# A change to a kernel

A Trainium2 kernel in raw Bass. Each change is traced through the code before it is run; then its result is given, and at the end why.

## The inputs

The reference program's inputs, by name, type and shape:

~~~text
x: float32 [2, 1024, 256]
ctx_1024: float32 [2, 77, 256]
L0_xattn_w_q: float32 [256, 256]
L0_xattn_w_k: float32 [256, 256]
L0_xattn_w_v: float32 [256, 256]
L0_xattn_w_o: float32 [256, 256]
L0_ffn_gate_w: float32 [8, 256]
L0_ffn_w1: float32 [8, 256, 256]
L0_ffn_w2: float32 [8, 256, 256]
L0_ffn_w3: float32 [8, 256, 256]
L0_ffn_sw1: float32 [256, 256]
L0_ffn_sw2: float32 [256, 256]
L0_ffn_sw3: float32 [256, 256]
L0_ffn_expert_bias: float32 [8]
~~~

## The kernel

This version passes the check below. Parts that the changes do not touch are left out, as marked.

~~~python
import numpy as np
import concourse.bass as bass
from concourse import mybir
F32 = mybir.dt.float32
F32R = mybir.dt.float32r
BF16 = mybir.dt.bfloat16
I32 = mybir.dt.int32
U32 = mybir.dt.uint32
ALU = mybir.AluOpType
ACT = mybir.ActivationFunctionType
AXX = mybir.AxisListType.X
P = 128
BATCH, SEQ, DIM = 2, 1024, 256
KEYS, HEADS = 77, 16
HD = DIM // HEADS
TOKENS = BATCH * SEQ
TILES = TOKENS // P
TILES_PER_BATCH = SEQ // P
KT = DIM // P
EXPERTS, TOPK = 8, 2
EPS = 1e-5
BANK = 512
HEADS_PER_BANK = 4
BANK_COLS = HEADS_PER_BANK * KEYS
HALF_COLS = HEADS * KEYS // 2
CHUNKS = -(-HEADS * KEYS // P)
PCOLS = CHUNKS * P
VHEADS = 3
VN = CHUNKS * VHEADS
HV = HD + 1
UP = 2 * DIM
EW = KT * UP + KT * DIM
PAD_TILES = 3
REGION = TOKENS + PAD_TILES * P
ROW = DIM + 3
ID_EVEN, SCORE, ID_ODD = DIM, DIM + 1, DIM + 2
RESULTS = TOPK * TOKENS
TILES_B = TOPK * TOKENS // P + EXPERTS - 1
SPLIT_STEPS = 12
SPLIT = EXPERTS * EW // SPLIT_STEPS
SUM_BUFS = 4
LIST_BUFS = 4
FIRST, LAST = -2, TILES + 1
ROUTE_LINKS, ROUTE_SCORES = 10, 8
LAST_ROUTE_MASK = 8
TABLE_TILES = 13
def head_base(c):
    return min(P * c // KEYS, HEADS - VHEADS)
def need(eng, semaphore, value):
    if not isinstance(value, int) or value > 0:
        eng.wait_ge(semaphore, value)
def live(known, shift):
    return known is None or 0 <= known + shift < TILES
def splitting(known):
    return known is None or 2 <= known < 2 + SPLIT_STEPS
def run_phase_a(eng, step):
    for i in range(FIRST, 4):
        step(i, i % 2, i, 0)
    for batch, (lo, hi) in enumerate(((4, TILES_PER_BATCH), (TILES_PER_BATCH, TILES - 2))):
        with eng.Fori(lo // 2, hi // 2) as turn:
            for par in range(2):
                step(turn * 2 + par, par, None, batch)
    for i in range(TILES - 2, LAST):
        step(i, i % 2, i, 1)
# ... lines 65 to 68 left out
        for buf in range(LIST_BUFS):
# ... lines 70 to 72 left out
def cols(n, width=DIM):
    return bass.ds(n * width, width)
def v3(t, a):
    return t.rearrange("p (a b) -> p a b", a=a)
def layer_kernel(nc, x, ctxt, wqt, wkt, wvt, wot, gatet, bias, wffn, out):
    def sb(name, n, dt=F32):
        return nc.alloc_sbuf_tensor(name, [P, n], dt)
    lists = nc.dram_tensor("lists", [EXPERTS * REGION + P, ROW], F32, kind="Internal").ap()
    value_rows = nc.dram_tensor("value_rows", [BATCH, HEADS * KEYS, HD], F32, kind="Internal").ap()
    results = nc.dram_tensor("results", [RESULTS + 2 * P, DIM], F32, kind="Internal").ap()
    resid = sb("resid", TILES * DIM)
    wq, wk, wv, wo = (sb(n, KT * DIM) for n in ("wq", "wk", "wv", "wo"))
# ... lines 85 to 87 left out
    bias_b = sb("bias_b", EXPERTS)
# ... lines 89 to 103 left out
    minus_half, silu_table = sb("minus_half", 1), sb("silu_table", 1)
    iota_e = sb("iota_e", EXPERTS)
# ... lines 106 to 109 left out
    ids = sb("ids", TILES * TOPK, I32)
    stats1, mv1, ve1, rstd1 = sb("stats1", 6), sb("mv1", 2), sb("ve1", 1), sb("rstd1", 1)
    stats2, mv2, ve2, rstd2 = sb("stats2", 6), sb("mv2", 2), sb("ve2", 1), sb("rstd2", 1)
# ... lines 113 to 118 left out
    attn, attn_t = sb("attn", DIM), sb("attn_t", DIM)
    xn2 = sb("xn2", 2 * (DIM + 1))
    x2_hi, x2_lo = sb("x2_hi", 2 * DIM, F32R), sb("x2_lo", 2 * DIM, F32R)
    act_s, silu_s, hid = sb("act_s", DIM), sb("silu_s", DIM), sb("hid", 2 * DIM)
    h_hi, h_lo = sb("h_hi", DIM, F32R), sb("h_lo", DIM, F32R)
    th8, score, ranked, top8 = (sb(n, EXPERTS) for n in ("th8", "score", "ranked", "top8"))
    top8_i = sb("top8_i", EXPERTS, U32)
    chosen_f = sb("chosen_f", TOPK)
    picked = sb("picked", TOPK * EXPERTS)
    mask_bf, mask_sum = sb("mask_bf", EXPERTS, BF16), sb("mask_sum", EXPERTS, BF16)
    onehot, picked_r = sb("onehot", 2 * TOPK * EXPERTS), sb("picked_r", TOPK * EXPERTS)
    scores2, ranks2 = sb("scores2", TILES * TOPK), sb("ranks2", TOPK)
    dest_f, dest = sb("dest_f", TOPK), sb("dest", 2 * TOPK, I32)
    row_space = sb("row_space", LIST_BUFS * ROW)
    scaled = list_rows = row_space
    v_raw = row_space[0:KEYS, 0:BATCH * DIM]
    v_rows = row_space[:, BATCH * DIM:BATCH * DIM + BATCH * CHUNKS * HD]
    counts, counts_i = sb("counts", EXPERTS), sb("counts_i", EXPERTS, I32)
# ... lines 137 to 143 left out
    psum = nc.alloc_psum_tensor("psum", [P, 8 * BANK], F32)
    bank = [psum[:, n * BANK:(n + 1) * BANK] for n in range(8)]
    o_b, q_b, t_b, h_b = bank[4:8]
# ... lines 147 to 149 left out
    s = {name: nc.alloc_semaphore(name) for name in (
# ... lines 151 to 159 left out
    split_in, scat = [s["split_in0"], s["split_in1"]], [s["scat0"], s["scat1"]]
    b_in, b_out = [s[f"b_in{n}"] for n in range(LIST_BUFS)], [s["b_out0"], s["b_out1"]]
    c_in = [s[f"c_in{n}"] for n in range(SUM_BUFS)]
    with nc.Block() as block:
# ... lines 164 to 221 left out
        def _(pool):
# ... lines 223 to 257 left out
            pool.iota(ids[:, :], pattern=[[P * TOPK, TILES], [1, TOPK]], base=0,
                      channel_multiplier=TOPK).then_inc(s["pads_done"], 1)
            def scatter(par):
                for k in range(TOPK):
                    n = par * TOPK + k
                    pool.indirect_dma_start(
                        lists, bass.IndirectOffsetOnAxis(ap=dest[:, n:n + 1], axis=0),
                        scaled[:, cols(n, ROW)], None).then_inc(scat[par], 16)
            def step(i, par, known, _):
                if live(known, -1):
                    pool.wait_ge(s["ln2_step"], 3 * i)
                    pool.tensor_tensor(rstd2[:, :], ve2[:, :], minus_half[:, :], ALU.pow).then_inc(s["pow2"], 1)
                if live(known, -3):
                    pool.wait_ge(s["scaled_done"], 3 * TOPK * (i - 2))
                    pool.wait_ge(s["dest_step"], 3 * (i - 2))
                if live(known, 2):
                    pool.wait_ge(s["ln1_step"], 3 * (i + 3))
                    pool.tensor_tensor(rstd1[:, :], ve1[:, :], minus_half[:, :], ALU.pow).then_inc(s["pow1"], 1)
                if live(known, -3):
                    if known == TILES + 1:
                        pool.wait_ge(s["pad_out"], 16 * (EXPERTS + 1))
                    scatter(1 - par)
                if known == -1:
                    pool.wait_ge(s["shared_hi"], 1)
                    pool.tensor_tensor(w_lo[:, cols(EXPERTS, EW)], w_stage[:, 0:EW],
                                       w_hi[:, cols(EXPERTS, EW)].bitcast(F32),
                                       ALU.subtract).then_inc(s["shared_lo"], 1)
                if splitting(known):
                    pool.wait_ge(s["split_hi"], i - 1)
                    pool.tensor_tensor(w_lo[:, cols(i - 2, SPLIT)], w_stage[:, cols(par, SPLIT)],
                                       w_hi[:, cols(i - 2, SPLIT)].bitcast(F32),
                                       ALU.subtract).then_inc(s["split_lo"], 1)
                if live(known, -2):
                    if known == 2:
                        pool.wait_ge(s["pads_done"], 6)
                    links = ROUTE_LINKS if known == TILES + 1 else ROUTE_SCORES
                    pool.wait_ge(s["route_step"], (i - 2) * ROUTE_LINKS + links)
                    need(pool, scat[par], (i - 2 - par) * 8 * TOPK)
                    for k in range(TOPK):
                        n = par * TOPK + k
                        a = n * ROW
                        score_k = scores2[:, cols((i - 2) * TOPK + k, 1)]
                        xs = xn2[:, cols(par, DIM + 1)]
                        pool.tensor_tensor(scaled[:, a:a + DIM], xs[:, 0:DIM],
                                           score_k.to_broadcast([P, DIM]), ALU.mult).then_inc(s["scaled_done"], 1)
                        pool.tensor_tensor(scaled[:, a + SCORE:a + SCORE + 1], xs[:, DIM:DIM + 1],
                                           score_k, ALU.mult).then_inc(s["scaled_done"], 1)
                        id_k = ids[:, cols((i - 2) * TOPK + k, 1)]
                        pool.tensor_copy(scaled[:, a + ID_EVEN:a + ID_ODD + 1:2].bitcast(I32),
                                         id_k.to_broadcast([P, 2])).then_inc(s["scaled_done"], 1)
            run_phase_a(pool, step)
            for i in (TILES + 1, TILES + 2):
                step(i, i % 2, i, 1)
            for j in range(TILES_B):
                par = j % 2
                pool.wait_ge(s["b_y"], j + 1)
                index = meta[:, 2 * j + par:2 * j + par + 1].bitcast(I32)
                pool.indirect_dma_start(
                    results, bass.IndirectOffsetOnAxis(ap=index, axis=0),
                    y_rows[:, cols(par)], None).then_inc(b_out[par], 16)
        @block.scalar
        def _(act):
# ... lines 320 to 338 left out
            def step(i, par, known, _):
                if live(known, -1):
                    act.wait_ge(s["ot_ps"], i)
                    act.activation(attn_t[:, :], q_b[:, 0:DIM], ACT.Copy).then_inc(s["ot_out"], 1)
                if live(known, 1):
                    act.wait_ge(s["t1_ps"], i + 2)
                    act.activation(xn_t[:, :], q_b[:, 0:DIM], ACT.Copy).then_inc(s["t1_out"], 1)
                if live(known, -2):
                    act.wait_ge(s["t2_ps"], i - 1)
                    act.activation(x2_hi[:, 0:DIM], t_b[:, 0:DIM], ACT.Copy).then_inc(s["x2_high"], 1)
                if live(known, 1):
                    act.wait_ge(s["q_ps"], i + 2)
                    act.activation(q_hi[:, :], q_b[:, 0:DIM], ACT.Copy).then_inc(s["q_high"], 1)
                if live(known, 0):
                    exponentials(i, 0)
                if live(known, -2):
                    act.wait_ge(s["h_ps"], i - 1)
                    need(act, s["silu_done"], i - 2)
                    act.activation(act_s[:, :], h_b[:, 0:DIM], ACT.Tanh, scale=0.5).then_inc(s["tanh_h"], 1)
                if live(known, 0):
                    exponentials(i, 1)
                if live(known, -2):
                    act.wait_ge(s["gate_ps"], i - 1)
                    act.activation(th8[:, :], t_b[:, 0:EXPERTS], ACT.Tanh, scale=0.5).then_inc(s["tanh_g"], 1)
                if live(known, 0):
                    for g in range(3):
                        act.wait_ge(s["pt_ps"], 3 * i + g + 1)
                        n = min(BANK, PCOLS - BANK * g)
                        act.activation(probs_t[:, BANK * g:BANK * g + n], bank[g][:, 0:n],
                                       ACT.Copy).then_inc(s["pt_out"], 1)
                if live(known, -2):
                    act.wait_ge(s["ht_ps"], i - 1)
                    act.activation(h_hi[:, :], t_b[:, 0:DIM], ACT.Copy).then_inc(s["h_high"], 1)
                if splitting(known):
                    act.wait_ge(split_in[par], (i - par) * 8)
                    act.activation(w_hi[:, cols(i - 2, SPLIT)], w_stage[:, cols(par, SPLIT)],
                                   ACT.Copy).then_inc(s["split_hi"], 1)
                if known == -1:
                    act.wait_ge(s["shared_in"], 16)
                    act.activation(w_hi[:, cols(EXPERTS, EW)], w_stage[:, 0:EW], ACT.Copy).then_inc(s["shared_hi"], 1)
            run_phase_a(act, step)
            act.wait_ge(s["t2_ps"], TILES)
            act.activation(x2_hi[:, 0:DIM], t_b[:, 0:DIM], ACT.Copy).then_inc(s["x2_high"], 1)
            act.wait_ge(s["gate_ps"], TILES)
            act.activation(th8[:, :], t_b[:, 0:EXPERTS], ACT.Tanh, scale=0.5).then_inc(s["tanh_g"], 1)
            act.wait_ge(s["h_ps"], TILES)
            act.wait_ge(s["silu_done"], TILES - 1)
            act.activation(act_s[:, :], h_b[:, 0:DIM], ACT.Tanh, scale=0.5).then_inc(s["tanh_h"], 1)
            act.wait_ge(s["ht_ps"], TILES)
            act.activation(h_hi[:, :], t_b[:, 0:DIM], ACT.Copy).then_inc(s["h_high"], 1)
            act.activation(silu_table[:, :], minus_half[:, :], ACT.Silu).then_inc(s["table_in"], 1)
            def x_high(j, par):
                act.wait_ge(s["b_t_ps"], j + 1)
                act.activation(x2_hi[:, cols(par)], q_b[:, 0:DIM], ACT.Copy).then_inc(s["b_x_high"], 1)
            def silu(j, par):
                act.wait_ge(s["b_h_ps"], j + 1)
                need(act, s["b_hid"], j)
                act.activation(act_s[:, :], hidden_b[par][:, 0:DIM], ACT.Silu).then_inc(s["b_silu"], 1)
            def step_b(j, buf, known):
                par = buf % 2
                act.wait_ge(s["b_ht_ps"], j + 1)
# ... lines 400 to 420 left out
        def _(dve):
            tt, stt, ts = dve.tensor_tensor, dve.scalar_tensor_tensor, dve.tensor_scalar
            def chain(semaphore, before):
                count = [0]
                def link(ins, until=True):
                    count[0] += 1
                    ins.then_inc(semaphore, 1)
                    if until:
                        dve.wait_ge(semaphore, before + count[0])
                return link
            def values(b):
                dve.wait_ge(s[f"v_in{b}"], 32)
                view = v3(vals[:, cols(b, VN * HV)], VN)
                rows = v3(v_rows[:, cols(b, CHUNKS * HD)], CHUNKS)
                for h in range(VHEADS):
                    tt(view[:, h::VHEADS, 0:HD], rows, val_mask[:, h::VHEADS].unsqueeze(2)
                       .to_broadcast([P, CHUNKS, HD]), ALU.mult).then_inc(s["v_done"], 1)
                dve.tensor_copy(view[:, :, HD:HV], val_mask[:, :].unsqueeze(2)).then_inc(s["v_done"], 1)
            def keys(b):
                for half in range(2):
                    for raw, part in ((k_raw_hi, k_hi), (k_raw_lo, k_lo)):
                        tt(v3(part[:, cols(b * 2 + half, BANK_COLS)], HEADS_PER_BANK),
                           raw[:, cols(half * BATCH + b, KEYS)].bitcast(F32).unsqueeze(1)
                           .to_broadcast([P, HEADS_PER_BANK, KEYS]),
                           head_mask[:, :].unsqueeze(2).to_broadcast([P, HEADS_PER_BANK, KEYS]),
                           ALU.mult).then_inc(s["k_masked"], 1)
            def less_max(g):
                tt(probs[:, cols(g, HALF_COLS)].rearrange("p (b h k) -> p b h k", b=2, k=KEYS),
                   score_view[:, 2 * g:2 * g + 2, :, :],
                   v3(row_max[:, cols(g, HEADS // 2)], 2).unsqueeze(3)
                   .to_broadcast([P, 2, HEADS_PER_BANK, KEYS]), ALU.subtract).then_inc(s["subbed"], 1)
            def step(i, par, known, _):
                if live(known, -3):
                    place = chain(s["dest_step"], (i - 3) * 3)
                    ranks = ranks2[:, :]
                    dve.wait_ge(s["rank_ps"], i - 2)
                    if known == TILES:
                        dve.tensor_copy(counts_i[:, :], t_b[:, EXPERTS:2 * EXPERTS]).then_inc(s["early_counts"], 1)
                    tt(v3(picked_r[:, :], TOPK), v3(onehot[:, cols(1 - par, TOPK * EXPERTS)], TOPK),
                       t_b[:, 0:EXPERTS].unsqueeze(1).to_broadcast([P, TOPK, EXPERTS]),
                       ALU.mult).then_inc(s["rank_read"], 1)
                if live(known, 0):
                    dve.wait_ge(s["s_ps"], i + 1)
                    dve.tensor_reduce(v3(row_max[:, :], 4), score_view, axis=AXX, op=ALU.max).then_inc(s["maxed"], 1)
                if live(known, -3):
                    dve.wait_ge(s["rank_read"], i - 2)
                    place(dve.tensor_reduce(ranks, v3(picked_r[:, :], TOPK), axis=AXX, op=ALU.add), until=False)
                if live(known, -2):
# ... lines 469 to 575 left out
                if known == FIRST:
# ... lines 577 to 581 left out
                    dve.wait_ge(s["gate_high"], 1)
                    tt(gate_lo[:, :], gate_raw[:, :], gate_hi[:, :].bitcast(F32), ALU.subtract).then_inc(s["gate_low"], 1)
                    dve.wait_ge(s["bias_in"], 16)
                    dve.wait_ge(s["filled"], 14)
                if known == 0:
                    keys(1)
                    values(1)
            run_phase_a(dve, step)
            last = TILES - 1
            def ranks_read(t, source):
                dve.wait_ge(s["rank_ps"], t + 1)
                tt(v3(picked_r[:, :], TOPK), v3(onehot[:, cols(t % 2, TOPK * EXPERTS)], TOPK),
                   source[:, 0:EXPERTS].unsqueeze(1).to_broadcast([P, TOPK, EXPERTS]),
                   ALU.mult).then_inc(s["rank_read"], 1)
                dve.wait_ge(s["rank_read"], t + 1)
            ranks_read(last - 1, t_b)
            place = chain(s["dest_step"], (last - 1) * 3)
            place(dve.tensor_reduce(ranks2[:, :], v3(picked_r[:, :], TOPK), axis=AXX, op=ALU.add))
            place(stt(dest_f[:, :], chosen_f[:, :], float(REGION), ranks2[:, :], ALU.mult, ALU.add), until=False)
            dve.wait_ge(s["x2_high"], TILES)
            tt(x2_lo[:, 0:DIM], t_b[:, 0:DIM], x2_hi[:, 0:DIM].bitcast(F32), ALU.subtract).then_inc(s["x2_low"], 1)
            dve.wait_ge(s["dest_step"], (last - 1) * 3 + 2)
            dve.wait_ge(s["scaled_done"], 3 * TOPK * last)
            place(dve.tensor_copy(dest[:, cols(1 - last % 2, TOPK)], dest_f[:, :]), until=False)
            link = chain(s["route_step"], last * ROUTE_LINKS)
            hot = onehot[:, cols(last % 2, TOPK * EXPERTS)]
            dve.wait_ge(s["tanh_g"], TILES)
            link(ts(score[:, :], th8[:, :], 0.5, 0.5, ALU.mult, ALU.add))
            link(tt(ranked[:, :], score[:, :], bias_b[:, :], ALU.add))
            link(dve.max(top8[:, :], ranked[:, :]))
            link(dve.max_index(top8_i[:, :], top8[:, :], ranked[:, :]))
            link(dve.tensor_copy(chosen_f[:, :], top8_i[:, 0:TOPK]))
            link(tt(v3(hot, TOPK), iota_e[:, :].unsqueeze(1).to_broadcast([P, TOPK, EXPERTS]),
                    chosen_f[:, :].unsqueeze(2).to_broadcast([P, TOPK, EXPERTS]), ALU.is_equal), until=False)
            link(tt(mask_sum[:, :], mask_sum[:, :], mask_bf[:, :], ALU.add))
            link(tt(mask_bf[:, :], hot[:, 0:EXPERTS], hot[:, EXPERTS:], ALU.add), until=False)
            link(tt(v3(picked[:, :], TOPK), v3(hot, TOPK),
                    score[:, :].unsqueeze(1).to_broadcast([P, TOPK, EXPERTS]), ALU.mult))
            link(dve.tensor_reduce(scores2[:, cols(last, TOPK)], v3(picked[:, :], TOPK), axis=AXX, op=ALU.add),
                 until=False)
            ranks_read(last, bank[1])
            place = chain(s["dest_step"], last * 3)
            place(dve.tensor_reduce(ranks2[:, :], v3(picked_r[:, :], TOPK), axis=AXX, op=ALU.add))
            place(stt(dest_f[:, :], chosen_f[:, :], float(REGION), ranks2[:, :], ALU.mult, ALU.add))
            dve.wait_ge(s["scaled_done"], 3 * TOPK * TILES)
            place(dve.tensor_copy(dest[:, cols(last % 2, TOPK)], dest_f[:, :]), until=False)
            dve.wait_ge(s["tanh_h"], TILES)
            stt(silu_s[:, :], act_s[:, :], 1.0, h_b[:, 0:DIM], ALU.add, ALU.mult).then_inc(s["silu_done"], 1)
            dve.wait_ge(s["silu_done"], TILES)
            stt(hid[:, 0:DIM], silu_s[:, :], 0.5, h_b[:, DIM:2 * DIM], ALU.mult, ALU.mult).then_inc(s["hid_done"], 1)
            link = chain(s["table_step"], 0)
            link(dve.tensor_copy(counts[:, :], bank[1][:, EXPERTS:2 * EXPERTS]))
            link(tt(v3(over[:, :], EXPERTS), counts[:, :].unsqueeze(2).to_broadcast([P, EXPERTS, TILES]),
                    iota_m[:, :].unsqueeze(1).to_broadcast([P, EXPERTS, TILES]), ALU.is_gt))
            link(dve.tensor_reduce(n_tiles[:, :], v3(over[:, :], EXPERTS), axis=AXX, op=ALU.add))
            dve.wait_ge(s["h_high"], TILES)
            tt(h_lo[:, :], t_b[:, 0:DIM], h_hi[:, :].bitcast(F32), ALU.subtract).then_inc(s["h_low"], 1)
            link(dve.tensor_tensor_scan(end_tile[:, :], ones_e[:, :], n_tiles[:, :], 0.0, ALU.mult, ALU.add))
            link(tt(v3(passed[:, :], TILES_B), iota_j[:, :].unsqueeze(2).to_broadcast([P, TILES_B, EXPERTS]),
                    end_tile[:, :].unsqueeze(1).to_broadcast([P, TILES_B, EXPERTS]), ALU.is_ge))
# ... lines 642 to 647 left out
            link(stt(row_f[:, :], row_f[:, :], float(P), before_f[:, :], ALU.mult, ALU.add))
            link(ts(row_i[:, :], row_f[:, :], float(EXPERTS * REGION), None, ALU.min), until=False)
            link(ts(column_i[:, :], expert_f[:, :], float(EXPERTS - 1), float(EW), ALU.min, ALU.mult), until=False)
            dve.wait_ge(s["y_ps"], TILES)
            x2 = resid[:, cols(last)]
            tt(x2, x2, h_b[:, 0:DIM], ALU.add).then_inc(s["acc_done"], 1)
            def x_low(j, par):
                dve.wait_ge(s["b_x_high"], j + 1)
                tt(x2_lo[:, cols(par)], q_b[:, 0:DIM], x2_hi[:, cols(par)].bitcast(F32),
                   ALU.subtract).then_inc(s["b_x_low"], 1)
            def keep_meta(j, buf):
                dve.wait_ge(s["b_t_ps"], j + 1)
                a = buf * ROW + (ID_EVEN, SCORE)[buf % 2]
                dve.tensor_copy(meta[:, cols(j, 2)].bitcast(I32),
                                list_rows[:, a:a + 2].bitcast(I32)).then_inc(s["b_meta"], 1)
            def hidden(j, par):
                dve.wait_ge(s["b_silu"], j + 1)
# ... lines 665 to 690 left out
        def _(pe):
            mm = pe.matmul
            def product(to, stationary, moving, start=True, stop=True):
                (ah, al), (bh, bl) = stationary, moving
                mm(to, ah, bl, start=start, stop=False)
                mm(to, al, bh, start=False, stop=False)
                return mm(to, ah, bh, start=False, stop=stop)
            def transposed(to, rows):
                for kt in range(KT):
                    last = pe.transpose(to[:, cols(kt, P)], rows[:, cols(kt, P)], ident[:, :])
                return last
# ... lines 702 to 709 left out
            def values():
                pe.wait_ge(s["wv_in"], 16)
                for b in range(BATCH):
                    for kt in range(KT):
                        last = mm(bank[0][0:KEYS, cols(b)], ctx_t[:, cols(kt * BATCH + b, KEYS)],
                                  wv[:, cols(kt)], start=kt == 0, stop=kt == KT - 1)
                last.then_inc(s["v_ps"], 1)
            def scores(half, batch):
                for r in range(2):
                    rows = slice(64 * r, 64 * r + 64)
                    q = [t[rows, cols(half, P)] for t in (q_hi, q_lo)]
                    k = [t[rows, cols(batch * 2 + half, BANK_COLS)] for t in (k_hi, k_lo)]
                    last = product(bank[2 * half + r][:, 0:BANK_COLS], q, k)
                return last
            def shared_gate_up():
                for kt in range(KT):
                    w = EXPERTS * EW + kt * UP
                    last = product(h_b, [t[:, cols(kt, P)] for t in (x2_hi, x2_lo)],
                                   [t[:, w:w + UP] for t in (w_hi, w_lo)],
                                   start=kt == 0, stop=kt == KT - 1)
                return last
            def shared_down():
                for kt in range(KT):
                    w = EXPERTS * EW + KT * UP + kt * DIM
                    last = product(h_b[:, 0:DIM], [t[:, cols(kt, P)] for t in (h_hi, h_lo)],
                                   [t[:, w:w + DIM] for t in (w_hi, w_lo)],
                                   start=kt == 0, stop=kt == KT - 1)
                return last
            def router():
                for kt in range(KT):
                    last = product(t_b[:, 0:EXPERTS], [t[:, cols(kt, P)] for t in (x2_hi, x2_lo)],
                                   [t[:, cols(kt, EXPERTS)] for t in (gate_hi, gate_lo)],
                                   start=kt == 0, stop=kt == KT - 1)
                return last
            def ranks(to):
                mm(to, upper[:, :], mask_bf[:, :], start=True, stop=False)
                return mm(to, ones[:, :], mask_sum[:, :], start=False, stop=True)
            def counts(to):
                mm(to[:, EXPERTS:2 * EXPERTS], ones[:, :], mask_sum[:, :], start=True, stop=False)
                mm(to[:, EXPERTS:2 * EXPERTS], ones[:, :], mask_bf[:, :], start=False, stop=True)
            def step(i, par, known, batch):
# ... lines 751 to 759 left out
                if live(known, -1):
                    pe.wait_ge(s["normed"], i)
                    transposed(q_b, attn).then_inc(s["ot_ps"], 1)
                if live(known, -3):
                    pe.wait_ge(s["route_step"], (i - 2) * ROUTE_LINKS)
                    if known == TILES:
                        counts(t_b)
                    ranks(t_b[:, 0:EXPERTS]).then_inc(s["rank_ps"], 1)
                if live(known, 0):
                    scores(1, batch).then_inc(s["s_ps"], 1)
                if live(known, 1):
# ... lines 771 to 773 left out
                    need(pe, s["ot_out"], i)
                    transposed(q_b, xn).then_inc(s["t1_ps"], 1)
                if live(known, -2):
                    pe.wait_ge(s["xn2_done"], i - 1)
                    need(pe, s["rank_read"], i - 2)
                    transposed(t_b, xn2[:, cols(par, DIM + 1)]).then_inc(s["t2_ps"], 1)
                if live(known, -1):
                    if known == 1:
                        pe.wait_ge(s["wo_in"], 16)
                    pe.wait_ge(s["ot_out"], i)
                    for kt in range(KT):
                        last = mm(o_b[:, 0:DIM], attn_t[:, cols(kt, P)], wo[:, cols(kt)],
                                  start=kt == 0, stop=kt == KT - 1)
                    last.then_inc(s["o_ps"], 1)
                if live(known, 1):
                    if known == -1:
                        pe.wait_ge(s["wq_in"], 16)
# ... lines 791 to 796 left out
                if live(known, -2):
                    if known == 2:
                        pe.wait_ge(s["shared_lo"], 1)
                        pe.wait_ge(s["gate_low"], 1)
                    pe.wait_ge(s["x2_low"], i - 1)
                    need(pe, s["acc_done"], i - 2)
                    shared_gate_up().then_inc(s["h_ps"], 1)
                    router().then_inc(s["gate_ps"], 1)
                if live(known, 0):
                    if known == 0:
                        pe.wait_ge(s["filled"], 14)
# ... lines 808 to 829 left out
                    last.then_inc(s["pv_ps"], 1)
                if live(known, -2):
                    pe.wait_ge(s["h_low"], i - 1)
                    shared_down().then_inc(s["y_ps"], 1)
            values()
            run_phase_a(pe, step)
            last_tile = TILES - 1
            pe.wait_ge(s["route_step"], last_tile * ROUTE_LINKS)
            ranks(t_b[:, 0:EXPERTS]).then_inc(s["rank_ps"], 1)
            pe.wait_ge(s["xn2_done"], TILES)
            pe.wait_ge(s["rank_read"], last_tile)
            transposed(t_b, xn2[:, cols(last_tile % 2, DIM + 1)]).then_inc(s["t2_ps"], 1)
            pe.wait_ge(s["x2_low"], TILES)
            router().then_inc(s["gate_ps"], 1)
            pe.wait_ge(s["acc_done"], last_tile)
            shared_gate_up().then_inc(s["h_ps"], 1)
            pe.wait_ge(s["route_step"], last_tile * ROUTE_LINKS + LAST_ROUTE_MASK)
            counts(bank[1])
            ranks(bank[1][:, 0:EXPERTS]).then_inc(s["rank_ps"], 1)
            pe.wait_ge(s["hid_done"], TILES)
            pe.wait_ge(s["tanh_g"], TILES)
            transposed(t_b, hid).then_inc(s["ht_ps"], 1)
            pe.wait_ge(s["h_low"], TILES)
            shared_down().then_inc(s["y_ps"], 1)
            pe.wait_ge(s["split_lo"], SPLIT_STEPS)
            pe.wait_ge(s["table_step"], TABLE_TILES)
            def rows_transposed(j):
                need(pe, s["b_x_low"], j)
                pe.wait_ge(b_in[j % LIST_BUFS], 16 * (j // LIST_BUFS + 1))
                transposed(q_b, list_rows[:, cols(j % LIST_BUFS, ROW)]).then_inc(s["b_t_ps"], 1)
            def first_column(j):
                return pe.value_load(column_i[0:1, j:j + 1], min_val=0, max_val=(EXPERTS - 1) * EW)
# ... lines 862 to 891 left out
_OUT = ((BATCH, SEQ, DIM), "float32")
def _partition_first(w_t):
    n = w_t.shape[-1]
    return np.ascontiguousarray(w_t.reshape(KT, P, n).transpose(1, 0, 2).reshape(P, KT * n))
def kernel(**inputs):
# ... lines 897 to 901 left out
    def expert(w1, w3, w2):
        up = _partition_first(np.concatenate([w1.T, w3.T], axis=1))
        return np.concatenate([up, _partition_first(w2.T)], axis=1)
# ... lines 905 to 918 left out
    args = [nc.dram_tensor(n, v.shape, mybir.dt.from_np(v.dtype), kind="ExternalInput").ap()
            for n, v in arrays.items()]
    out = nc.dram_tensor("out_x", (TOKENS, DIM), mybir.dt.from_np(np.dtype(_OUT[1])), kind="ExternalOutput").ap()
# ... lines 922 to 925 left out
~~~

## The check

Each version is built for the chip and then run in the instruction-level simulator with its race detector on. The run must end, and the outputs must be finite and agree with the reference within bounds. A version can fail by a data race, a semaphore race, a deadlock, NaN or inf, wrong values, a read of memory that it has not written, or a refusal by the build. The simulator fills memory that was never written with NaN and refuses most reads of bytes that still belong to an earlier tile.

## Change 1, to the kernel above

~~~diff
--- before.py
+++ after.py
@@ -40,7 +40,8 @@
 SPLIT = EXPERTS * EW // SPLIT_STEPS
 SUM_BUFS = 4
 LIST_BUFS = 4
-FIRST, LAST = -2, TILES + 1
+FIRST, LAST = -2, TILES
+TILE_A, TILE_B = TILES - 2, TILES - 1
 ROUTE_LINKS, ROUTE_SCORES = 10, 8
 LAST_ROUTE_MASK = 8
 TABLE_TILES = 13
@@ -263,6 +264,21 @@
                     pool.indirect_dma_start(
                         lists, bass.IndirectOffsetOnAxis(ap=dest[:, n:n + 1], axis=0),
                         scaled[:, cols(n, ROW)], None).then_inc(scat[par], 16)
+            def scale_rows(t, par, links):
+                pool.wait_ge(s["route_step"], t * ROUTE_LINKS + links)
+                need(pool, scat[par], (t - par) * 8 * TOPK)
+                for k in range(TOPK):
+                    n = par * TOPK + k
+                    a = n * ROW
+                    score_k = scores2[:, cols(t * TOPK + k, 1)]
+                    xs = xn2[:, cols(par, DIM + 1)]
+                    pool.tensor_tensor(scaled[:, a:a + DIM], xs[:, 0:DIM],
+                                       score_k.to_broadcast([P, DIM]), ALU.mult).then_inc(s["scaled_done"], 1)
+                    pool.tensor_tensor(scaled[:, a + SCORE:a + SCORE + 1], xs[:, DIM:DIM + 1],
+                                       score_k, ALU.mult).then_inc(s["scaled_done"], 1)
+                    pool.tensor_copy(scaled[:, a + ID_EVEN:a + ID_ODD + 1:2].bitcast(I32),
+                                     ids[:, cols(t * TOPK + k, 1)].to_broadcast([P, 2])
+                                     ).then_inc(s["scaled_done"], 1)
             def step(i, par, known, _):
                 if live(known, -1):
                     pool.wait_ge(s["ln2_step"], 3 * i)
@@ -274,8 +290,6 @@
                     pool.wait_ge(s["ln1_step"], 3 * (i + 3))
                     pool.tensor_tensor(rstd1[:, :], ve1[:, :], minus_half[:, :], ALU.pow).then_inc(s["pow1"], 1)
                 if live(known, -3):
-                    if known == TILES + 1:
-                        pool.wait_ge(s["pad_out"], 16 * (EXPERTS + 1))
                     scatter(1 - par)
                 if known == -1:
                     pool.wait_ge(s["shared_hi"], 1)
@@ -290,24 +304,18 @@
                 if live(known, -2):
                     if known == 2:
                         pool.wait_ge(s["pads_done"], 6)
-                    links = ROUTE_LINKS if known == TILES + 1 else ROUTE_SCORES
-                    pool.wait_ge(s["route_step"], (i - 2) * ROUTE_LINKS + links)
-                    need(pool, scat[par], (i - 2 - par) * 8 * TOPK)
-                    for k in range(TOPK):
-                        n = par * TOPK + k
-                        a = n * ROW
-                        score_k = scores2[:, cols((i - 2) * TOPK + k, 1)]
-                        xs = xn2[:, cols(par, DIM + 1)]
-                        pool.tensor_tensor(scaled[:, a:a + DIM], xs[:, 0:DIM],
-                                           score_k.to_broadcast([P, DIM]), ALU.mult).then_inc(s["scaled_done"], 1)
-                        pool.tensor_tensor(scaled[:, a + SCORE:a + SCORE + 1], xs[:, DIM:DIM + 1],
-                                           score_k, ALU.mult).then_inc(s["scaled_done"], 1)
-                        id_k = ids[:, cols((i - 2) * TOPK + k, 1)]
-                        pool.tensor_copy(scaled[:, a + ID_EVEN:a + ID_ODD + 1:2].bitcast(I32),
-                                         id_k.to_broadcast([P, 2])).then_inc(s["scaled_done"], 1)
+                    scale_rows(i - 2, par, ROUTE_SCORES)
             run_phase_a(pool, step)
-            for i in (TILES + 1, TILES + 2):
-                step(i, i % 2, i, 1)
+            pool.wait_ge(s["ln2_step"], 3 * TILES)
+            pool.tensor_tensor(rstd2[:, :], ve2[:, :], minus_half[:, :], ALU.pow).then_inc(s["pow2"], 1)
+            for t, links in ((TILE_A, ROUTE_SCORES), (TILE_B, ROUTE_LINKS), (TILES, None)):
+                pool.wait_ge(s["scaled_done"], 3 * TOPK * t)
+                pool.wait_ge(s["dest_step"], 3 * t)
+                if t > TILE_A:
+                    pool.wait_ge(s["pad_out"], 16 * (EXPERTS + 1))
+                scatter((t - 1) % 2)
+                if links:
+                    scale_rows(t, t % 2, links)
             for j in range(TILES_B):
                 par = j % 2
                 pool.wait_ge(s["b_y"], j + 1)
@@ -377,15 +385,23 @@
                     act.wait_ge(s["shared_in"], 16)
                     act.activation(w_hi[:, cols(EXPERTS, EW)], w_stage[:, 0:EW], ACT.Copy).then_inc(s["shared_hi"], 1)
             run_phase_a(act, step)
-            act.wait_ge(s["t2_ps"], TILES)
-            act.activation(x2_hi[:, 0:DIM], t_b[:, 0:DIM], ACT.Copy).then_inc(s["x2_high"], 1)
-            act.wait_ge(s["gate_ps"], TILES)
-            act.activation(th8[:, :], t_b[:, 0:EXPERTS], ACT.Tanh, scale=0.5).then_inc(s["tanh_g"], 1)
-            act.wait_ge(s["h_ps"], TILES)
+            def copied(to, source, ready, value, done):
+                act.wait_ge(s[ready], value)
+                act.activation(to, source, ACT.Copy).then_inc(s[done], 1)
+            def tanh(to, source, ready, value, done):
+                act.wait_ge(s[ready], value)
+                act.activation(to, source, ACT.Tanh, scale=0.5).then_inc(s[done], 1)
+            copied(attn_t[:, :], q_b[:, 0:DIM], "ot_ps", TILES, "ot_out")
+            copied(x2_hi[:, cols(0)], t_b[:, 0:DIM], "t2_ps", TILES - 1, "x2_high")
+            tanh(th8[:, :], t_b[:, 0:EXPERTS], "gate_ps", TILES - 1, "tanh_g")
+            tanh(act_s[:, :], h_b[:, 0:DIM], "h_ps", TILES - 1, "tanh_h")
+            copied(x2_hi[:, cols(1)], q_b[:, 0:DIM], "t2_ps", TILES, "x2_high")
+            act.wait_ge(s["route_step"], TILE_A * ROUTE_LINKS + 1)
+            tanh(th8[:, :], t_b[:, 0:EXPERTS], "gate_ps", TILES, "tanh_g")
             act.wait_ge(s["silu_done"], TILES - 1)
-            act.activation(act_s[:, :], h_b[:, 0:DIM], ACT.Tanh, scale=0.5).then_inc(s["tanh_h"], 1)
-            act.wait_ge(s["ht_ps"], TILES)
-            act.activation(h_hi[:, :], t_b[:, 0:DIM], ACT.Copy).then_inc(s["h_high"], 1)
+            tanh(act_s[:, :], bank[0][:, 0:DIM], "h_ps", TILES, "tanh_h")
+            copied(h_hi[:, :], t_b[:, 0:DIM], "ht_ps", TILES - 1, "h_high")
+            copied(h_hi[:, :], q_b[:, 0:DIM], "ht_ps", TILES, "h_high")
             act.activation(silu_table[:, :], minus_half[:, :], ACT.Silu).then_inc(s["table_in"], 1)
             def x_high(j, par):
                 act.wait_ge(s["b_t_ps"], j + 1)
@@ -454,8 +470,6 @@
                     place = chain(s["dest_step"], (i - 3) * 3)
                     ranks = ranks2[:, :]
                     dve.wait_ge(s["rank_ps"], i - 2)
-                    if known == TILES:
-                        dve.tensor_copy(counts_i[:, :], t_b[:, EXPERTS:2 * EXPERTS]).then_inc(s["early_counts"], 1)
                     tt(v3(picked_r[:, :], TOPK), v3(onehot[:, cols(1 - par, TOPK * EXPERTS)], TOPK),
                        t_b[:, 0:EXPERTS].unsqueeze(1).to_broadcast([P, TOPK, EXPERTS]),
                        ALU.mult).then_inc(s["rank_read"], 1)
@@ -587,55 +601,94 @@
                     keys(1)
                     values(1)
             run_phase_a(dve, step)
-            last = TILES - 1
             def ranks_read(t, source):
                 dve.wait_ge(s["rank_ps"], t + 1)
                 tt(v3(picked_r[:, :], TOPK), v3(onehot[:, cols(t % 2, TOPK * EXPERTS)], TOPK),
                    source[:, 0:EXPERTS].unsqueeze(1).to_broadcast([P, TOPK, EXPERTS]),
                    ALU.mult).then_inc(s["rank_read"], 1)
                 dve.wait_ge(s["rank_read"], t + 1)
-            ranks_read(last - 1, t_b)
-            place = chain(s["dest_step"], (last - 1) * 3)
-            place(dve.tensor_reduce(ranks2[:, :], v3(picked_r[:, :], TOPK), axis=AXX, op=ALU.add))
-            place(stt(dest_f[:, :], chosen_f[:, :], float(REGION), ranks2[:, :], ALU.mult, ALU.add), until=False)
-            dve.wait_ge(s["x2_high"], TILES)
-            tt(x2_lo[:, 0:DIM], t_b[:, 0:DIM], x2_hi[:, 0:DIM].bitcast(F32), ALU.subtract).then_inc(s["x2_low"], 1)
-            dve.wait_ge(s["dest_step"], (last - 1) * 3 + 2)
-            dve.wait_ge(s["scaled_done"], 3 * TOPK * last)
-            place(dve.tensor_copy(dest[:, cols(1 - last % 2, TOPK)], dest_f[:, :]), until=False)
-            link = chain(s["route_step"], last * ROUTE_LINKS)
-            hot = onehot[:, cols(last % 2, TOPK * EXPERTS)]
-            dve.wait_ge(s["tanh_g"], TILES)
-            link(ts(score[:, :], th8[:, :], 0.5, 0.5, ALU.mult, ALU.add))
-            link(tt(ranked[:, :], score[:, :], bias_b[:, :], ALU.add))
-            link(dve.max(top8[:, :], ranked[:, :]))
-            link(dve.max_index(top8_i[:, :], top8[:, :], ranked[:, :]))
-            link(dve.tensor_copy(chosen_f[:, :], top8_i[:, 0:TOPK]))
-            link(tt(v3(hot, TOPK), iota_e[:, :].unsqueeze(1).to_broadcast([P, TOPK, EXPERTS]),
-                    chosen_f[:, :].unsqueeze(2).to_broadcast([P, TOPK, EXPERTS]), ALU.is_equal), until=False)
-            link(tt(mask_sum[:, :], mask_sum[:, :], mask_bf[:, :], ALU.add))
-            link(tt(mask_bf[:, :], hot[:, 0:EXPERTS], hot[:, EXPERTS:], ALU.add), until=False)
-            link(tt(v3(picked[:, :], TOPK), v3(hot, TOPK),
-                    score[:, :].unsqueeze(1).to_broadcast([P, TOPK, EXPERTS]), ALU.mult))
-            link(dve.tensor_reduce(scores2[:, cols(last, TOPK)], v3(picked[:, :], TOPK), axis=AXX, op=ALU.add),
-                 until=False)
-            ranks_read(last, bank[1])
-            place = chain(s["dest_step"], last * 3)
-            place(dve.tensor_reduce(ranks2[:, :], v3(picked_r[:, :], TOPK), axis=AXX, op=ALU.add))
-            place(stt(dest_f[:, :], chosen_f[:, :], float(REGION), ranks2[:, :], ALU.mult, ALU.add))
-            dve.wait_ge(s["scaled_done"], 3 * TOPK * TILES)
-            place(dve.tensor_copy(dest[:, cols(last % 2, TOPK)], dest_f[:, :]), until=False)
-            dve.wait_ge(s["tanh_h"], TILES)
-            stt(silu_s[:, :], act_s[:, :], 1.0, h_b[:, 0:DIM], ALU.add, ALU.mult).then_inc(s["silu_done"], 1)
-            dve.wait_ge(s["silu_done"], TILES)
-            stt(hid[:, 0:DIM], silu_s[:, :], 0.5, h_b[:, DIM:2 * DIM], ALU.mult, ALU.mult).then_inc(s["hid_done"], 1)
+            def places(t):
+                place = chain(s["dest_step"], t * 3)
+                place(dve.tensor_reduce(ranks2[:, :], v3(picked_r[:, :], TOPK), axis=AXX, op=ALU.add))
+                place(stt(dest_f[:, :], chosen_f[:, :], float(REGION), ranks2[:, :], ALU.mult, ALU.add))
+                dve.wait_ge(scat[t % 2], 16 * TOPK * (t // 2))
+                place(dve.tensor_copy(dest[:, cols(t % 2, TOPK)], dest_f[:, :]), until=False)
+            def low_part(to, source, high, ready, value, done):
+                dve.wait_ge(s[ready], value)
+                tt(to, source, high.bitcast(F32), ALU.subtract).then_inc(s[done], 1)
+            def scores_of(t, link):
+                dve.wait_ge(s["tanh_g"], t + 1)
+                link(ts(score[:, :], th8[:, :], 0.5, 0.5, ALU.mult, ALU.add))
+                link(tt(ranked[:, :], score[:, :], bias_b[:, :], ALU.add))
+            def experts_of(t, link):
+                hot = onehot[:, cols(t % 2, TOPK * EXPERTS)]
+                link(dve.max(top8[:, :], ranked[:, :]))
+                link(dve.max_index(top8_i[:, :], top8[:, :], ranked[:, :]))
+                link(dve.tensor_copy(chosen_f[:, :], top8_i[:, 0:TOPK]))
+                link(tt(v3(hot, TOPK), iota_e[:, :].unsqueeze(1).to_broadcast([P, TOPK, EXPERTS]),
+                        chosen_f[:, :].unsqueeze(2).to_broadcast([P, TOPK, EXPERTS]), ALU.is_equal))
+            def picks_of(t, link):
+                link(tt(v3(picked[:, :], TOPK), v3(onehot[:, cols(t % 2, TOPK * EXPERTS)], TOPK),
+                        score[:, :].unsqueeze(1).to_broadcast([P, TOPK, EXPERTS]), ALU.mult))
+                link(dve.tensor_reduce(scores2[:, cols(t, TOPK)], v3(picked[:, :], TOPK), axis=AXX, op=ALU.add),
+                     until=False)
+            def mask_of(t, link):
+                hot = onehot[:, cols(t % 2, TOPK * EXPERTS)]
+                dve.wait_ge(s["rank_ps"], t)
+                link(tt(mask_sum[:, :], mask_sum[:, :], mask_bf[:, :], ALU.add))
+                link(tt(mask_bf[:, :], hot[:, 0:EXPERTS], hot[:, EXPERTS:], ALU.add), until=False)
+            def gated(t, source):
+                dve.wait_ge(s["tanh_h"], t + 1)
+                stt(silu_s[:, :], act_s[:, :], 1.0, source[:, 0:DIM], ALU.add, ALU.mult).then_inc(s["silu_done"], 1)
+                dve.wait_ge(s["silu_done"], t + 1)
+                stt(hid[:, cols(t % 2)], silu_s[:, :], 0.5, source[:, DIM:2 * DIM],
+                    ALU.mult, ALU.mult).then_inc(s["hid_done"], 1)
+            def shared_added(t, source):
+                dve.wait_ge(s["y_ps"], t + 1)
+                acc = resid[:, cols(t)]
+                tt(acc, acc, source[:, 0:DIM], ALU.add).then_inc(s["acc_done"], 1)
+            dve.wait_ge(s["rank_ps"], TILE_A)
+            dve.tensor_copy(counts_i[:, :], t_b[:, EXPERTS:2 * EXPERTS]).then_inc(s["early_counts"], 1)
+            ranks_read(TILE_A - 1, t_b)
+            low_part(x2_lo[:, cols(0)], t_b[:, 0:DIM], x2_hi[:, cols(0)], "x2_high", TILES - 1, "x2_low")
+            places(TILE_A - 1)
+            x1 = resid[:, cols(TILE_B)]
+            norm = chain(s["ln2_step"], TILE_B * 3)
+            dve.wait_ge(s["o_ps"], TILES)
+            tt(x1, x1, o_b[:, 0:DIM], ALU.add).then_inc(s["x1_done"], 1)
+            dve.wait_ge(s["x1_done"], TILES)
+            norm(dve.bn_stats(stats2[:, :], x1))
+            norm(dve.bn_aggr(mv2[:, :], stats2[:, :]))
+            norm(ts(ve2[:, :], mv2[:, 1:2], EPS, None, ALU.add), until=False)
+            link_a = chain(s["route_step"], TILE_A * ROUTE_LINKS)
+            scores_of(TILE_A, link_a)
+            dve.wait_ge(s["pow2"], TILES)
+            dve.wait_ge(s["scaled_done"], 3 * TOPK * TILE_A)
+            ts(xn2[:, (TILE_B % 2) * (DIM + 1):(TILE_B % 2) * (DIM + 1) + DIM], x1, mv2[:, 0:1], rstd2[:, :],
+               ALU.subtract, ALU.mult).then_inc(s["xn2_done"], 1)
+            experts_of(TILE_A, link_a)
+            picks_of(TILE_A, link_a)
+            mask_of(TILE_A, link_a)
+            low_part(x2_lo[:, cols(1)], q_b[:, 0:DIM], x2_hi[:, cols(1)], "x2_high", TILES, "x2_low")
+            ranks_read(TILE_A, bank[1])
+            places(TILE_A)
+            link_b = chain(s["route_step"], TILE_B * ROUTE_LINKS)
+            gated(TILE_A, h_b)
+            scores_of(TILE_B, link_b)
+            experts_of(TILE_B, link_b)
+            mask_of(TILE_B, link_b)
+            picks_of(TILE_B, link_b)
+            ranks_read(TILE_B, bank[2])
+            places(TILE_B)
+            low_part(h_lo[:, :], t_b[:, 0:DIM], h_hi[:, :], "h_high", TILES - 1, "h_low")
+            gated(TILE_B, bank[0])
+            shared_added(TILE_A, h_b)
             link = chain(s["table_step"], 0)
-            link(dve.tensor_copy(counts[:, :], bank[1][:, EXPERTS:2 * EXPERTS]))
+            link(dve.tensor_copy(counts[:, :], bank[2][:, EXPERTS:2 * EXPERTS]))
             link(tt(v3(over[:, :], EXPERTS), counts[:, :].unsqueeze(2).to_broadcast([P, EXPERTS, TILES]),
                     iota_m[:, :].unsqueeze(1).to_broadcast([P, EXPERTS, TILES]), ALU.is_gt))
             link(dve.tensor_reduce(n_tiles[:, :], v3(over[:, :], EXPERTS), axis=AXX, op=ALU.add))
-            dve.wait_ge(s["h_high"], TILES)
-            tt(h_lo[:, :], t_b[:, 0:DIM], h_hi[:, :].bitcast(F32), ALU.subtract).then_inc(s["h_low"], 1)
+            low_part(h_lo[:, :], q_b[:, 0:DIM], h_hi[:, :], "h_high", TILES, "h_low")
             link(dve.tensor_tensor_scan(end_tile[:, :], ones_e[:, :], n_tiles[:, :], 0.0, ALU.mult, ALU.add))
             link(tt(v3(passed[:, :], TILES_B), iota_j[:, :].unsqueeze(2).to_broadcast([P, TILES_B, EXPERTS]),
                     end_tile[:, :].unsqueeze(1).to_broadcast([P, TILES_B, EXPERTS]), ALU.is_ge))
@@ -648,9 +701,7 @@
             link(stt(row_f[:, :], row_f[:, :], float(P), before_f[:, :], ALU.mult, ALU.add))
             link(ts(row_i[:, :], row_f[:, :], float(EXPERTS * REGION), None, ALU.min), until=False)
             link(ts(column_i[:, :], expert_f[:, :], float(EXPERTS - 1), float(EW), ALU.min, ALU.mult), until=False)
-            dve.wait_ge(s["y_ps"], TILES)
-            x2 = resid[:, cols(last)]
-            tt(x2, x2, h_b[:, 0:DIM], ALU.add).then_inc(s["acc_done"], 1)
+            shared_added(TILE_B, bank[0])
             def x_low(j, par):
                 dve.wait_ge(s["b_x_high"], j + 1)
                 tt(x2_lo[:, cols(par)], q_b[:, 0:DIM], x2_hi[:, cols(par)].bitcast(F32),
@@ -721,23 +772,28 @@
                     k = [t[rows, cols(batch * 2 + half, BANK_COLS)] for t in (k_hi, k_lo)]
                     last = product(bank[2 * half + r][:, 0:BANK_COLS], q, k)
                 return last
-            def shared_gate_up():
+            def projected():
+                for kt in range(KT):
+                    last = mm(o_b[:, 0:DIM], attn_t[:, cols(kt, P)], wo[:, cols(kt)],
+                              start=kt == 0, stop=kt == KT - 1)
+                last.then_inc(s["o_ps"], 1)
+            def shared_gate_up(to, buf):
                 for kt in range(KT):
                     w = EXPERTS * EW + kt * UP
-                    last = product(h_b, [t[:, cols(kt, P)] for t in (x2_hi, x2_lo)],
+                    last = product(to, [t[:, cols(buf * KT + kt, P)] for t in (x2_hi, x2_lo)],
                                    [t[:, w:w + UP] for t in (w_hi, w_lo)],
                                    start=kt == 0, stop=kt == KT - 1)
                 return last
-            def shared_down():
+            def shared_down(to):
                 for kt in range(KT):
                     w = EXPERTS * EW + KT * UP + kt * DIM
-                    last = product(h_b[:, 0:DIM], [t[:, cols(kt, P)] for t in (h_hi, h_lo)],
+                    last = product(to[:, 0:DIM], [t[:, cols(kt, P)] for t in (h_hi, h_lo)],
                                    [t[:, w:w + DIM] for t in (w_hi, w_lo)],
                                    start=kt == 0, stop=kt == KT - 1)
                 return last
-            def router():
+            def router(buf):
                 for kt in range(KT):
-                    last = product(t_b[:, 0:EXPERTS], [t[:, cols(kt, P)] for t in (x2_hi, x2_lo)],
+                    last = product(t_b[:, 0:EXPERTS], [t[:, cols(buf * KT + kt, P)] for t in (x2_hi, x2_lo)],
                                    [t[:, cols(kt, EXPERTS)] for t in (gate_hi, gate_lo)],
                                    start=kt == 0, stop=kt == KT - 1)
                 return last
@@ -762,8 +818,6 @@
                     transposed(q_b, attn).then_inc(s["ot_ps"], 1)
                 if live(known, -3):
                     pe.wait_ge(s["route_step"], (i - 2) * ROUTE_LINKS)
-                    if known == TILES:
-                        counts(t_b)
                     ranks(t_b[:, 0:EXPERTS]).then_inc(s["rank_ps"], 1)
                 if live(known, 0):
                     scores(1, batch).then_inc(s["s_ps"], 1)
@@ -781,10 +835,7 @@
                     if known == 1:
                         pe.wait_ge(s["wo_in"], 16)
                     pe.wait_ge(s["ot_out"], i)
-                    for kt in range(KT):
-                        last = mm(o_b[:, 0:DIM], attn_t[:, cols(kt, P)], wo[:, cols(kt)],
-                                  start=kt == 0, stop=kt == KT - 1)
-                    last.then_inc(s["o_ps"], 1)
+                    projected()
                 if live(known, 1):
                     if known == -1:
                         pe.wait_ge(s["wq_in"], 16)
@@ -800,8 +851,8 @@
                         pe.wait_ge(s["gate_low"], 1)
                     pe.wait_ge(s["x2_low"], i - 1)
                     need(pe, s["acc_done"], i - 2)
-                    shared_gate_up().then_inc(s["h_ps"], 1)
-                    router().then_inc(s["gate_ps"], 1)
+                    shared_gate_up(h_b, 0).then_inc(s["h_ps"], 1)
+                    router(0).then_inc(s["gate_ps"], 1)
                 if live(known, 0):
                     if known == 0:
                         pe.wait_ge(s["filled"], 14)
@@ -830,27 +881,40 @@
                     last.then_inc(s["pv_ps"], 1)
                 if live(known, -2):
                     pe.wait_ge(s["h_low"], i - 1)
-                    shared_down().then_inc(s["y_ps"], 1)
+                    shared_down(h_b).then_inc(s["y_ps"], 1)
             values()
             run_phase_a(pe, step)
-            last_tile = TILES - 1
-            pe.wait_ge(s["route_step"], last_tile * ROUTE_LINKS)
+            pe.wait_ge(s["route_step"], TILE_A * ROUTE_LINKS)
+            counts(t_b)
             ranks(t_b[:, 0:EXPERTS]).then_inc(s["rank_ps"], 1)
+            pe.wait_ge(s["normed"], TILES)
+            transposed(q_b, attn).then_inc(s["ot_ps"], 1)
+            pe.wait_ge(s["xn2_done"], TILES - 1)
+            pe.wait_ge(s["rank_read"], TILE_A)
+            transposed(t_b, xn2[:, cols(TILE_A % 2, DIM + 1)]).then_inc(s["t2_ps"], 1)
+            pe.wait_ge(s["ot_out"], TILES)
+            projected()
+            pe.wait_ge(s["x2_low"], TILES - 1)
+            router(0).then_inc(s["gate_ps"], 1)
+            pe.wait_ge(s["acc_done"], TILE_A)
+            shared_gate_up(h_b, 0).then_inc(s["h_ps"], 1)
             pe.wait_ge(s["xn2_done"], TILES)
-            pe.wait_ge(s["rank_read"], last_tile)
-            transposed(t_b, xn2[:, cols(last_tile % 2, DIM + 1)]).then_inc(s["t2_ps"], 1)
+            transposed(q_b, xn2[:, cols(TILE_B % 2, DIM + 1)]).then_inc(s["t2_ps"], 1)
+            pe.wait_ge(s["route_step"], TILE_B * ROUTE_LINKS)
+            ranks(bank[1][:, 0:EXPERTS]).then_inc(s["rank_ps"], 1)
             pe.wait_ge(s["x2_low"], TILES)
-            router().then_inc(s["gate_ps"], 1)
-            pe.wait_ge(s["acc_done"], last_tile)
-            shared_gate_up().then_inc(s["h_ps"], 1)
-            pe.wait_ge(s["route_step"], last_tile * ROUTE_LINKS + LAST_ROUTE_MASK)
-            counts(bank[1])
-            ranks(bank[1][:, 0:EXPERTS]).then_inc(s["rank_ps"], 1)
-            pe.wait_ge(s["hid_done"], TILES)
-            pe.wait_ge(s["tanh_g"], TILES)
-            transposed(t_b, hid).then_inc(s["ht_ps"], 1)
-            pe.wait_ge(s["h_low"], TILES)
-            shared_down().then_inc(s["y_ps"], 1)
+            pe.wait_ge(s["tanh_g"], TILES - 1)
+            router(1).then_inc(s["gate_ps"], 1)
+            shared_gate_up(bank[0], 1).then_inc(s["h_ps"], 1)
+            pe.wait_ge(s["route_step"], TILE_B * ROUTE_LINKS + LAST_ROUTE_MASK)
+            counts(bank[2])
+            ranks(bank[2][:, 0:EXPERTS]).then_inc(s["rank_ps"], 1)
+            for t, rows_b, to in ((TILE_A, t_b, h_b), (TILE_B, q_b, bank[0])):
+                pe.wait_ge(s["hid_done"], t + 1)
+                pe.wait_ge(s["tanh_g"], TILES)
+                transposed(rows_b, hid[:, cols(t % 2)]).then_inc(s["ht_ps"], 1)
+                pe.wait_ge(s["h_low"], t + 1)
+                shared_down(to).then_inc(s["y_ps"], 1)
             pe.wait_ge(s["split_lo"], SPLIT_STEPS)
             pe.wait_ge(s["table_step"], TABLE_TILES)
             def rows_transposed(j):
~~~

### Trace

1. Hunks in order.
- Constants: LAST falls from 17 to 16; TILE_A=14, TILE_B=15. Phase A now ends with step 15.
- Pool: `scale_rows` is factored out. The pad_out wait moves to a tail that does pow2 for tile 15, scatters 13, 14, 15 and scales 14, 15.
- ACT: the tail has ten evacuations over q_b, t_b, h_b and bank[0], into attn_t, x2_hi halves 0/1, th8, act_s, h_hi.
- DVE: the early counts copy leaves `step`; the tail interleaves tiles 14 and 15; `dest` is guarded by scat; counts come from bank[2].
- PE: `projected` is factored out; `shared_gate_up`, `shared_down` and `router` gain arguments; the tail uses bank[0], bank[1], bank[2].

2. Does the tail replace all of old step 16? That step was live for -1 (tile 15), -2 (tile 14) and -3 (tile 13).
- PE: counts and ranks 13, ot 15, t2 14, o 15, router and gate/up 14, ht and down 14 all reappear.
- ACT: attn_t 15 and x2_hi, th8, act_s, h_hi for 14 reappear.
- Pool: pow2 15, scatter 13, scale 14 reappear.
- DVE: part of its step is left out. Its old tail added only tile 15 to resid, so tile 14 was added in step 16 under -2, and tile 13 is added in step 15. Thus `pe.wait_ge(s["acc_done"], TILE_A)` (14) is met. Whether `normed` reaches 16 in step 15 rests on unprinted lines; nothing printed contradicts it.

3. Route counts. For A, link_a starts at 140: scores_of 141-142, experts_of 143-146, picks 147-148, mask 149-150. Pool's ROUTE_SCORES wait is 148, where scores2 is written. For B, from 150: scores 152, experts 156, mask 157-158, picks 159-160. PE waits 150+8=158, the mask_bf write; Pool waits 160. The differing order of picks and mask matches the two constants.

4. Pool semaphores by number.
- t=14: scaled_done 84, dest_step 42, scatter(1) for tile 13; then scale_rows(14, 0) waits scat[0] ≥ 14·16=224, seven even tiles of 32.
- t=15: scaled_done 90, dest_step 45, pad_out, scatter(0); scale_rows(15, 1) waits scat[1] ≥ 224, tiles 1 to 13.
- t=16: 96, 48, scatter(1), no scaling.

Tile 13 still goes without the pad wait, while 14 and 15 have it, as before at known 17.

5. Can `dest` be overwritten while a scatter reads it? `dve.wait_ge(scat[t % 2], 16 * TOPK * (t // 2))`: places(13) asks scat[1] ≥ 192 (tiles 1 to 11), places(14) asks scat[0] ≥ 224 (0 to 12), places(15) asks scat[1] ≥ 224 (1 to 13). Each value is the total of everything issued: the next scatter on that semaphore waits for the dest_step that this copy increments. So no later DMA can fill the count, the hazard the Trainium skill gives for DMAs sharing a semaphore.

6. DVE start against PE. PE does counts(t_b), ranks; rank_ps=14. DVE copies counts_i, then ranks_read makes rank_read 14; only then does PE transpose xn2[0] into t_b. Earlier readers of t_b ended with h_low 14, awaited by PE in step 15. ACT's first job, attn_t, needs ot_ps 16, which PE issues before t2 15; then x2_high=15 and DVE writes x2_lo[0].

7. Layer norm of tile 15. PE waits ot_out 16, projects, o_ps=16. DVE adds into resid and waits x1_done 16; the norm chain runs 45 to 48, and Pool's pow answers 48. In between, scores_of(14) needs tanh_g 15, from router(0) after x2_low 15. The xn2[1] write waits pow2 16 and scaled_done 84, so Pool has finished tile 13's reads. PE's own read of tile 13 there preceded x2_high 14.

8. Is act_s overwritten early for tile 14, since the silu_done wait is gone there? h_ps 15 follows acc_done 14, which needs y_ps 14, hence hid 14 and the silu read. Ordered. For tile 15, `act.wait_ge(s["silu_done"], TILES - 1)` is explicit. th8 is guarded by route_step 141, the increment of its only reader.

9. q_b's three uses. ot 15 is read by ACT (PE waits ot_out 16 before the next write). xn2 15 is read by ACT and then DVE (PE waits x2_low 16). hid 15 is read by ACT and DVE (PE waits h_low 16 before phase B's transpose). DVE's reads wait for x2_high or h_high, so ACT and DVE do not share the bank at one time.

10. t_b and h_b. router(1) waits tanh_g 15. The hid transpose waits tanh_g 16. gated(14, h_b) waits tanh_h 15, after ACT's read; shared_down(h_b) follows hid_done 15. DVE reads h_b again only after y_ps 15.

11. Banks 0, 1, 2. Their last phase-A use is probs transposes, copied by ACT to probs_t; the wait before PV is cut, but PV consumes those copies and normed 16 follows PV. bank[0]: gate/up 15, ACT tanh, DVE after tanh_h 16, shared_down after hid_done 16, DVE after y_ps 16. bank[1] holds only ranks 14. bank[2] holds counts then ranks; the second start clears bits, not the counts' data, by the Trainium skill's PSUM page, and counts is already finished.

12. Could phase B overwrite bank[0] before shared_added(15)? table_step 13 may come earlier, and hidden_b is left out. The first PE write then is q_b; an expert product needs x2_lo, and x_low is queued on DVE behind shared_added. The strict FIFO the skill states for VectorE covers this.

13. SBUF reuse. mask_of waits rank_ps t before changing mask_sum and mask_bf, so PE's reads are over. chosen_f is replaced after places of the previous tile. onehot uses t%2 and its previous occupant has been ranked. hid halves are 0 and 1; x2 halves via `cols(buf * KT + kt, P)` give 256 to 511 for buf 1, inside 512. h_hi is rewritten after ht_ps 16, behind shared_down(14); matmuls complete in program order by the skill, and DVE's reading ended at h_low 15.

14. Same-engine DVE reads: ranks_read, silu_s, onehot, picked, mask_sum, dest_f all wait. Unwaited links (ve2, dest, scores2, mask_bf) have consumers that wait on their counts; mask_of(15) reads mask_bf after rank_ps 15, which followed 150.

15. Deadlock walk. x2_high 16 needs ACT past tanh of h_ps 15, which needs acc_done 14: met. t2 16 needs xn2_done 16, earlier in DVE. ranks 14 needs 150, done. tanh_g 16 needs x2_low 16, done. h_ps 16 is issued before PE waits 158. h_high 15 needs ACT past h_ps 16 and silu_done 15, both earlier. h_high 16 needs ht_ps 16, after gated(15) and h_low 15. DVE reaches low_part 16 past shared_added(14), whose y_ps 15 follows h_low 15. No cycle.

16. Legality: each DVE op takes at most one PSUM tensor, Pool touches none, and outputs stay within one bank. No allocation grows.

17. No fault follows. The riskiest access is the reuse of bank[0] for tile 15's gate/up and down, closed by `pe.wait_ge(s["hid_done"], t + 1)` and by DVE's queue order before phase B. What remains open is the cut DVE step (normed). The forecast is a pass.

Verdict before the run: it passes the check (chance of passing: 84 in 100).

### Result

The version passed the check.

## Why change 1 passed

A near version failed with a data race:

~~~text
RaceCondition: Single-core race (core 0)
READ(row_space) without proper synchronization with prior op WRITE(row_space) which is Pool instruction #199, but this READ is only synchronized with Pool instructions through #196. The current op is SDMA packets on SWDGE queue 0 (qPoolDynamic) engines 0,1,2,3,4,5,6,7,8,9,10,11,12,13,14,15 (#26 on engine 0).
Prior Instruction I-901 :  PL TensorTensor wait:S[scat1]>=192 out=[dt.float32@row_space_set+518:[[1036, 128], [1, 256]]] in=[dt.float32@xn2_set+257:[[514, 128], [1, 256]], dt.float32@scores2_set+26:[[32, 128], [0, 256]]] op=AluOpType.mult  update:S[scaled_done]++1
[cut]
~~~

From that version to this one:

~~~diff
--- before.py
+++ after.py
@@ -310,4 +310,5 @@
             pool.tensor_tensor(rstd2[:, :], ve2[:, :], minus_half[:, :], ALU.pow).then_inc(s["pow2"], 1)
             for t, links in ((TILE_A, ROUTE_SCORES), (TILE_B, ROUTE_LINKS), (TILES, None)):
+                pool.wait_ge(s["scaled_done"], 3 * TOPK * t)
                 pool.wait_ge(s["dest_step"], 3 * t)
                 if t > TILE_A:
~~~

The weakest place is Pool's new tail, at the scatter of tile 13. `scatter((t - 1) % 2)` with t = 14 reads the rows of `scaled` that `scale_rows(13, 1)` wrote in step 15. The line `pool.wait_ge(s["scaled_done"], 3 * TOPK * t)` asks 84, that is 14 tiles of 6 increments, so all of tile 13's writes are complete.

The near version differs by that line alone. Its message names the write: output offset 518 = 2·259 is slot n = 2, `scores2` offset 26 is tile 13, and the wait is scat1 at 192. The reader is a DMA on Pool's queue, synchronized only through #196 while the write is #199; that it is tile 13's scatter is likely, since the message prints no id for it.

Dest_step 42 cannot stand in. `places(13)` waits on `scat` before it writes `dest`, whereas the old tail's DVE code waited on `scaled_done` there. Passing step 16 was protected by `pool.wait_ge(s["scaled_done"], 3 * TOPK * (i - 2))`, also 84.

The message sets the rule: Pool's program order does not order its earlier write before the DMA's read. The skill's GPSIMD page agrees that completion gates only what waits on the semaphore. A chip run of either version is not run.

The trace in hindsight. Step 4 decided it: "scaled_done 84, dest_step 42, scatter(1)" gives the needed wait the right value. It did not say that dest_step no longer implies finished rows, though step 5 examined the changed `dest` guard; step 17 ranked bank[0] as riskier.

Step 1 is false at "ten evacuations": the listed destinations get nine, five before and including the second `x2_hi` half, then four.

Steps 2 and 11 rested on left-out DVE and PE lines for tile 13's addition, `normed` and the PV order; step 12 rested on left-out phase B lines. The pass settles in the simulator that acc_done reaches 14 and normed 16, and that no race on bank[0] was reported.

To carry over. When a loop's last steps are unrolled into a tail and a guard moves from one semaphore to another, check that each Pool-issued DMA still waits for completion of the Pool writes it reads, not only for its index being ready.
